# A change to a kernel

A Trainium2 kernel in raw Bass. Each change is traced through the code before it is run; then its result is given, and at the end why.

## The inputs

The reference program's inputs, by name, type and shape:

~~~text
L0_attn_x: float32 [2, 1024, 256]
L0_attn_W_qkv: float32 [768, 256]
L0_attn_b_qkv: float32 [768]
L0_attn_W_out: float32 [256, 256]
L0_attn_b_out: float32 [256]
L0_ffn_gate_w: float32 [16, 256]
L0_ffn_expert_up_w: float32 [16, 352, 256]
L0_ffn_expert_down_w: float32 [16, 256, 176]
L0_ffn_shared_up_w: float32 [704, 256]
L0_ffn_shared_down_w: float32 [256, 352]
L0_c: float32 [2, 256]
L0_wmod: float32 [256, 1536]
~~~

## The kernel

This version passes the check below. Parts that the changes do not touch are left out, as marked.

~~~python
from contextlib import ExitStack
import concourse.bass as bass
from concourse import mybir
F32 = mybir.dt.float32
BF16 = mybir.dt.bfloat16
ALU = mybir.AluOpType
ACT = mybir.ActivationFunctionType
AX = mybir.AxisListType
P = 128
B, S, H = 2, 1024, 256
NH, HD = 16, 16
T = B * S
KH = H // P
NT = T // P
CH = 512
NC = T // CH
TPC = CH // P
HG = 4
NG = NH // HG
NIT = B * NG
KT = S // P
EPS = 1e-5
SCALE = float(HD) ** -0.5
NEG = -1.0e30
F32R = mybir.dt.float32r
NE, EI = 16, 176
NGR, TOPG, TOPK = 4, 2, 4
EPG = NE // NGR
SI = 2 * EI
NSH = -(-SI // P)
NRT = NE * EI // P
NFT = NSH + NRT
WF = 2 * KH * P + H
CWRING = 2
CW_LAG = 4
WRING = 5
AHEAD = 2
assert NFT % WRING == 0 and NRT % CWRING == 0
CW_RUNS = [[(e, max(0, e * EI - i * P), min(P, (e + 1) * EI - i * P))
            for e in range(i * P // EI, ((i + 1) * P - 1) // EI + 1)] for i in range(NRT)]
def cw_count(i):
    return 16 * sum(len(CW_RUNS[k]) for k in range(i % CWRING, i + 1, CWRING))
ROUTE_STEPS = 24
SLOTS = 3
LAST_SLOT = (NIT - 1) % SLOTS
SLOT_ORDER = [i for i in range(SLOTS) if i != LAST_SLOT] + [LAST_SLOT]
EARLY_BYTES = 4 * (4 * KH * CH + 2 * CH + 2 * KH * 2 * H + 2 * KH * H + KH * 6 * H + 4 + H)
LATE_BYTES = 4 * (2 * KH * CH + TPC * H + B * KH * H + KH * NE + NE * NE + NGR * NGR
                  + TPC * (6 + 8 * NE + 3 * NGR + 2 * NGR * NGR + 2 * NE * NE)
                  + (CWRING + 1) * CH)
Q_PARTS = (0, 1, 2, 0, 1, 0)
K_PARTS = (0, 0, 0, 1, 1, 2)
NPR = len(Q_PARTS) * HD
NAUG = NPR + 3
STAGE_DMAS = S // CH + 1
PART_RUNS = (((0, 3, 0), (3, 2, 0), (5, 1, 0)), ((0, 3, 0), (3, 2, 1), (5, 1, 2)))
assert all(Q_PARTS[f + i] == p + i for f, n, p in PART_RUNS[0] for i in range(n))
assert all(K_PARTS[f + i] == p for f, n, p in PART_RUNS[1] for i in range(n))
ROWS = [(i, True, 0, (i + 1) * P) for i in range(TPC)]
for _i in range(TPC, KT):
    ROWS += [(_i, False, 0, CH), (_i, True, CH, (_i + 1) * P - CH)]
STEPS = [(qc, kt) for qc in range(S // CH) for kt in range(TPC * (qc + 1))]
NS = len(STEPS)
UNITS = len(ROWS) * HG
HEADS = NS * HG
EXP = 2
RING = 3
assert UNITS % RING == 0 and HEADS % RING == 0
assert len(ROWS) == NS
def on_diagonal(s):
    qc, kt = STEPS[s]
    return kt >= TPC * qc
EXTRA = 120
PRODUCTS_AFTER = HG - 1
def masked_before(s):
    return sum(HG // 2 for t in range(s) if on_diagonal(t))
NMASK = masked_before(NS)
def interleave():
    unit_cost = [w + 200 for _, _, _, w in ROWS for _ in range(HG)]
    head_cost = [CH - max(0, kt - TPC * qc) * P + EXTRA for qc, kt in STEPS for _ in range(HG)]
    order, u, units, heads = [], 0, 0, 0
    for p in range(HEADS):
        s = p // HG
        order.append(("scores", p))
        heads += head_cost[p]
        while u < UNITS and units * sum(head_cost) < heads * sum(unit_cost):
            order.append(("unit", u))
            units += unit_cost[u]
            u += 1
            if u == HG * TPC:
                order.append(("parts", 0))
        if p % HG == PRODUCTS_AFTER:
            order.append(("products", s - 1))
            if s == 1:
                order.append(("max", 1))
            if s == 3:
                order.append(("out", 1))
            if s == 6:
                order.append(("max", 0))
            if s == 8:
                order.append(("out", 0))
    assert u == UNITS and order.index(("parts", 0)) < order.index(("max", 0))
    return order
ORDER = interleave()
BACK = (7, 4)
LATE_TURN, LATE_ROOT, LATE_TURN2 = (0, 7), 3, 5
M_ORDER = (0, 2, 1, 3)
QK_RING = 3
PER = 3
OVER = PER * (4 * KH + 4)
LN2_STEPS = 2 * TPC + 2
STATS_AT, AGGR_AT, ROOT_AT, NORM_AT = 1, 2, 3, 4
TURN2_AT = (6, 8)
LOGITS_AT = 10
SOFTMAX_AT, EXP_AT, ROUTE_AT = 11, 12, 13
TURNW_AT = NFT - 1
PROJECT = {}
for _c, _f in ((2, 12), (3, 18)):
    PROJECT.update({_f: [("turn", _c, 0)], _f + 1: [("turn", _c, 1)], _f + 2: [("project", _c, 0)],
                    _f + 4: [("project", _c, 1)]})
def LATE_BANK(c, i):
    return i if c < S // CH else 7
def program(nc, x, wqk, bqk, wv, bv, wout, bout, cT, wmod, wgate, wffn, qkd, cwd, out):
    with ExitStack() as ctx:
        scope = [ctx]
        def sb(name, shape, dt):
            return scope[-1].enter_context(nc.sbuf_tensor(name, shape, dt))
        def sem(name):
            return ctx.enter_context(nc.semaphore(name))
        X = sb("X", [P, NT, H], F32)
        Wo = sb("Wo", [P, KH, H], F32)
        Bo = sb("Bo", [P, H], F32)
        cS = sb("cS", [P, KH, B], F32)
        cE = sb("cE", [P, 3, KH, B], F32)
        modT = sb("modT", [P, 10, B], F32)
        gbS, gbN, gbA = (sb(n, [P, KH, B], F32) for n in ("gbS", "gbN", "gbA"))
        gate = sb("gate", [P, B, H], F32)
        gbias = sb("gbias", [P, B, H], F32)
        ident = sb("ident", [P, P], F32)
        identb = sb("identb", [P, P], BF16)
        mask = sb("mask", [P, P], BF16)
        stats = sb("stats", [P, NT, 6], F32)
        mv = sb("mv", [P, NT, 2], F32)
        vare, rvar, rstd = (sb(n, [P, NT], F32) for n in ("vare", "rvar", "rstd"))
        stats2 = sb("stats2", [P, TPC, 6], F32)
        mv2 = sb("mv2", [P, TPC, 2], F32)
        vare2, rvar2, rstd2 = (sb(n, [P, TPC], F32) for n in ("vare2", "rvar2", "rstd2"))
        modC = sb("modC", [P, 6, NC], F32)
        AP = sb("AP", [P, 2, 3, 4, CH], BF16)
        PT = [AP[:, i] for i in range(2)]
        A = AP[:, :, :, :, :].rearrange("p i a m c -> p (i a m c)").bitcast(F32)[:, 0:NIT * CH].rearrange(
            "p (q t n d) -> p q t n d", n=NIT, q=S // CH, t=TPC)
        OT = [sb(f"OT{i}", [P, CH], F32) for i in range(2)]
        mxA = sb("mxA", [P, KT, HG], F32)
        mxB = sb("mxB", [P, TPC, HG], F32)
        mr = sb("mr", [P, HG, TPC], F32)
        MP = sb("MP", [P, 3, HG, TPC], BF16)
        MT = [sb(f"MT{i}", [3 * HG * TPC, P], BF16) for i in range(2)]
        R = sb("R", [P, TPC, HG], F32)
        tick = sb("tick", [P, NMASK], F32)
        early = ctx.enter_context(ExitStack())
        scope.append(early)
        hh = [sb(f"hh{i}", [P, KH, CH], F32R) for i in range(2)]
        hl = [sb(f"hl{i}", [P, KH, CH], F32R) for i in range(2)]
        Rq = [sb(f"Rq{i}", [P, CH], F32) for i in range(2)]
        Wqkh, Wqkl = (sb(n, [P, KH, 2 * H], F32R) for n in ("Wqkh", "Wqkl"))
        Wvh, Wvl = (sb(n, [P, KH, H], F32R) for n in ("Wvh", "Wvl"))
        Wm = sb("Wm", [P, KH, 6 * H], F32)
        Bqk = sb("Bqk", [P, 4], F32)
        Bv = sb("Bv", [P, H], F32)
        scope.pop().close()
        AT = sb("AT", [P, KH, CH], F32)
        xm = sb("xm", [P, TPC, H], F32)
        hv = sb("hv", [P, KH, CH], F32)
        Wog = sb("Wog", [P, B, KH, H], F32)
        Wg = sb("Wg", [P, KH, NE], F32)
        lower = sb("lower", [P, NE, NE], F32)
        lowg = sb("lowg", [P, NGR, NGR], F32)
        cwT = sb("cwT", [NE, CH], F32)
        cwb = [sb(f"cwb{i}", [P, CH], F32) for i in range(CWRING)]
        rt = {name: sb("rt_" + name, [P, TPC] + shape, F32) for name, shape in (
            ("max", []), ("sum", []), ("rec", []), ("logit", [NE]), ("exp", [NE]), ("score", [NE]), ("group", [NGR]),
            ("ggt", [NGR, NGR]), ("geq", [NGR, NGR]), ("grank", [NGR]),
            ("gsel", [NGR]), ("kept", [NE]), ("masked", [NE]), ("gt", [NE, NE]), ("eq", [NE, NE]),
            ("rank", [NE]), ("w", [NE]), ("wsum", []), ("weps", []), ("wrec", []), ("cw", [NE]))}
        pad = EARLY_BYTES - LATE_BYTES
        if pad > 0:
            sb("room", [P, pad // 4], F32)
        scope.append(ctx.enter_context(ExitStack()))
        Vall = sb("Vall", [P, NIT, KT, HG, 32], F32)
        Qs, Ks, Vst = {}, {}, {}
        for i in SLOT_ORDER:
            Qs[i] = sb(f"Qs{i}", [P, S // CH, HG, CH], BF16)
            Ks[i] = sb(f"Ks{i}", [P, HG, S], BF16)
            Vst[i] = sb(f"Vst{i}", [P, KT, HG * 32], F32)
        Pr = [sb(f"Pr{i}", [P, 2, CH], F32) for i in range(4)]
        raw = Qs[2][:, :, :, :].rearrange("p a j c -> p (a j c)").bitcast(F32)
        Wqk = raw[:, 0:KH * 2 * H].rearrange("p (k n) -> p k n", k=KH)
        Wv = raw[:, KH * 2 * H:KH * 3 * H].rearrange("p (k n) -> p k n", k=KH)
        cB = raw[:, KH * 3 * H:KH * 3 * H + KH * B * P].rearrange("p (k b n) -> p k b n", k=KH, b=B)
        xn = [Pr[i][:, :, :].rearrange("p a (t h) -> p (a t) h", h=H) for i in range(2)]
        Fq = [Pr[2 + m // 2][:, m % 2, :] for m in range(4)]
        gsgn, gneg, gabs = (Vst[i][:, 0:KT // 2, :].rearrange("p k (b h) -> p (k b h)", b=1).rearrange(
            "p (b h) -> p b h", b=B) for i in range(3))
        scope.pop().close()
        Wr = [sb(f"Wr{i}", [P, WF], F32) for i in range(WRING)]
        Wh = [sb(f"Wh{i}", [P, WF], F32R) for i in range(WRING)]
        Wl = [sb(f"Wl{i}", [P, WF], F32R) for i in range(WRING)]
        Hh = sb("Hh", [P, NC, KH, CH], F32R)
        Hl = sb("Hl", [P, NC, KH, CH], F32R)
        sg = [sb(f"sg{i}", [P, CH], F32) for i in range(2)]
        su = [sb(f"su{i}", [P, CH], F32) for i in range(2)]
        sw = [sb(f"sw{i}", [P, CH], F32) for i in range(2)]
        ah = [sb(f"ah{i}", [P, CH], F32R) for i in range(2)]
        al = [sb(f"al{i}", [P, CH], F32R) for i in range(2)]
        Ys = sb("Ys", [P, KH, CH], F32)
        allb = [ctx.enter_context(nc.psum_tensor(f"bank{i}", [P, CH], F32))[:, :] for i in range(8)]
        mbank, ebank, pvb, tb = allb[0:RING], allb[RING:2 * RING], allb[6], allb[7]
        x_in = [sem(f"x_in{c}") for c in range(NC)]
        c_in = sem("c_in")
        mod_in = sem("mod_in")
        qk_in = sem("qk_in")
        v_in = sem("v_in")
        w_in = sem("w_in")
        ident_done = sem("ident_done")
        const_done = sem("const_done")
        negc_exp = sem("negc_exp")
        silu_c = sem("silu_c")
        mod_ps = sem("mod_ps")
        mod_read = sem("mod_read")
        gate_ps = sem("gate_ps")
        gate_step = sem("gate_step")
        modC_done = sem("modC_done")
        ln_step = sem("ln_step")
        rstd_done = sem("rstd_done")
        xn_ready = sem("xn_ready")
        xnT_ps = sem("xnT_ps")
        hT_ready = sem("hT_ready")
        hT_low = sem("hT_low")
        wsplit_hi = sem("wsplit_hi")
        wsplit_lo = sem("wsplit_lo")
        qk_ps = sem("qk_ps")
        qk_read = sem("qk_read")
        parts_done = [sem(f"parts_done{i}") for i in range(B)]
        split_step = [sem(f"split_step{i}") for i in range(B)]
        parts_out = [sem(f"parts_out{i}") for i in range(2)]
        v_ps = sem("v_ps")
        v_read = sem("v_read")
        staged_v = [sem(f"staged_v{i}") for i in range(SLOTS)]
        staged = [sem(f"staged{i}") for i in range(SLOTS)]
        m_ps = sem("m_ps")
        m_red = sem("m_red")
        mp_step = sem("mp_step")
        mpT_ps = sem("mpT_ps")
        t_read = sem("t_read")
        aug_in = [[sem(f"aug_in{i}_{h}") for h in range(2)] for i in range(SLOTS)]
        e_ps = sem("e_ps")
        exp_done = sem("exp_done")
        masked = sem("masked")
        pv_done = sem("pv_done")
        xg_ready = sem("xg_ready")
        ot_ready = sem("ot_ready")
        oT_ps = sem("oT_ps")
        rec_done = sem("rec_done")
        aT_ps = sem("aT_ps")
        aT_ready = sem("aT_ready")
        y_ps = sem("y_ps")
        xb_ready = sem("xb_ready")
        wog_done = sem("wog_done")
        x1_ready = sem("x1_ready")
        out_done = sem("out_done")
        fconst = sem("fconst")
        ln2_step = sem("ln2_step")
        rstd2_done = sem("rstd2_done")
        xm_ready = sem("xm_ready")
        wg_in = sem("wg_in")
        x2T_ps = sem("x2T_ps")
        h2_ready = sem("h2_ready")
        h2_hi = sem("h2_hi")
        h2_split = sem("h2_split")
        logit_ps = sem("logit_ps")
        logit_read = sem("logit_read")
        rexp_done = sem("rexp_done")
        route_step = sem("route_step")
        cwT_ps = sem("cwT_ps")
        cwT_ready = sem("cwT_ready")
        w_raw = [sem(f"w_raw{i}") for i in range(WRING)]
        w_hi = sem("w_hi")
        w_lo = sem("w_lo")
        cw_out = sem("cw_out")
        cw_in = [sem(f"cw_in{i}") for i in range(CWRING)]
        silu_done = sem("silu_done")
        u_read = sem("u_read")
        u_ps = sem("u_ps")
        g_ps = sem("g_ps")
        hi_done = sem("hi_done")
        cwb_read = sem("cwb_read")
        a_ready = sem("a_ready")
        down_done = sem("down_done")
        y_read = sem("y_read")
        yT_ps = sem("yT_ps")
        fin_done = sem("fin_done")
        W_DMAS = 3
        N_CONST = 5 + SLOTS
        block = ctx.enter_context(nc.Block())
        def t_event(n, kind):
            last = isinstance(n, int) and n == NIT - 1
            return n * 4 + {"max1": 2, "out1": 3, "max0": 4, "out0": 4 if last else 5}[kind]
        def low_part(eng, ops, c):
            for k in range(KH):
                eng.wait_ge(hT_ready, 2 * (KH * c + k) + 2)
                ops.tensor_tensor(hl[c % 2][:, k, :], OT[k][:, :], hh[c % 2][:, k, :].bitcast(F32),
                                  ALU.subtract).then_inc(hT_low, 1)
        def aug(queue, slot, half):
            for part in range(3):
                queue.dma_start(
                    Qs[slot][NPR + part:NPR + part + 1, half, :, :].rearrange("o j (i q) -> o (j i) q", i=TPC),
                    MT[half][part * HG * TPC:(part + 1) * HG * TPC, :]
                ).then_inc(aug_in[slot][half], 16)
# ... lines 320 to 334 left out
        def attention(body):
            def place(n, k=0):
                return lambda d=0: ((n + d) % SLOTS, k + (n + d) // SLOTS)
            def run(eng):
                body(-1, place(-1), True, False)
                body(0, place(0), True, False)
                with eng.Fori(0, (NIT - 2) // SLOTS) as k:
                    for j in range(SLOTS):
                        body(k * SLOTS + (1 + j), place(1 + j, k), False, False)
                body(NIT - 1, place(NIT - 1), False, True)
            return run
        def attention_loads(body):
            def run(eng):
                body(-1, 2, False)
                with eng.Fori(0, (NIT - 2) // SLOTS) as k:
                    for j in range(SLOTS):
                        body(k * SLOTS + j, j, True)
                for n in (NIT - 2, NIT - 1):
                    body(n, n % SLOTS, False)
            return run
        def chunks(body):
            def run(eng):
                body(0, True, False)
                with eng.Fori(1, NC - 1) as c:
                    body(c, False, False)
                body(NC - 1, False, True)
            return run
        @block.sync
        def _(sp):
            def load_x(c):
                sp.dma_start(X[:, c * TPC:(c + 1) * TPC, :],
                             x[c * CH:(c + 1) * CH, :].rearrange("(t p) h -> p t h", p=P)).then_inc(x_in[c], 16)
# ... lines 367 to 379 left out
            def write_parts(c):
                for i in range(4):
                    write_tile(c, i)
            def write_tile(c, i):
                b, half, m = c // (S // CH), c % (S // CH), M_ORDER[i]
                sp.wait_ge(parts_done[b], 4 * half + i + 1)
                rows = qkd[m // KH, b, (m % KH) * P:(m % KH + 1) * P, :, half * CH:(half + 1) * CH]
                for first, count, part in PART_RUNS[m // KH]:
                    src = PT[c % 2][:, part:part + 1, m, :].broadcast_to([P, count, CH]) if m // KH else (
                        PT[c % 2][:, part:part + count, m, :])
                    sp.dma_start(rows[:, first:first + count, :], src).then_inc(parts_out[c % 2], 16)
            def stage(n, slot):
                q, k = (qkd[t].rearrange("b (g j d) i s -> (b g) (d i) j s", g=NG, j=HG)[bass.ds(n, 1)].rearrange(
                    "a d j s -> (a d) j s") for t in range(2))
                for half in range(S // CH):
                    sp.dma_start(Qs[slot][0:NPR, half, :, :], q[:, :, half * CH:(half + 1) * CH]).then_inc(staged[slot], 16)
                sp.dma_start(Ks[slot][0:NPR, :, :], k).then_inc(staged[slot], 16)
            def stage_values(n, slot):
                sp.dma_start(Vst[slot][:, :, :],
                             Vall[:, bass.ds(n, 1), :, :, :].rearrange("p a k j d -> p (a k) (j d)")).then_inc(staged_v[slot], 16)
# ... lines 400 to 451 left out
            def spread(c, f):
                i = f - NSH
                if i < 0:
                    return
                if not (isinstance(c, int) and c == 0 and i < CWRING):
                    sp.wait_ge(cwb_read, c * NRT + (i - CWRING + 1))
                for e, lo, hi in CW_RUNS[i]:
                    sp.dma_start(cwb[i % CWRING][lo:hi, :],
                                 cwd[e:e + 1, bass.ds(c * CH, CH)].broadcast_to([hi - lo, CH])).then_inc(cw_in[i % CWRING], 16)
            def store(c):
                sp.wait_ge(fin_done, c * 2 + 2)
                sp.dma_start(out[bass.ds(c * CH, CH), :].rearrange("(t p) h -> p t h", p=P),
                             X[:, bass.ds(c * TPC, TPC), :]).then_inc(out_done, 16)
# ... lines 465 to 541 left out
            def ffn(c):
                for f in range(NFT):
                    r = f % WRING
                    pool.wait_ge(w_hi, c * NFT + (f + 1))
                    if not (isinstance(c, int) and c == 0 and f < WRING):
                        pool.wait_ge(down_done, c * NFT + (f - WRING + 1))
                    nc.gpsimd.tensor_tensor(Wl[r][:, :], Wr[r][:, :], Wh[r][:, :].bitcast(F32), ALU.subtract).then_inc(w_lo, 1)
# ... lines 549 to 554 left out
        def _(act):
            act.wait_ge(c_in, 16)
            nc.scalar.activation(cE[:, 0], cS[:, :, :], ACT.Exp, scale=-1.0).then_inc(negc_exp, 1)
            def root_first(c):
                act.wait_ge(ln_step, LN2_STEPS * (c + 1))
                cols = slice(c * TPC, (c + 1) * TPC)
                nc.scalar.activation(rstd[:, cols], rvar[:, cols], ACT.Sqrt).then_inc(rstd_done, 1)
# ... lines 562 to 582 left out
            def round_tile(c, i):
                act.wait_ge(split_step[1], 2 * (4 * (c % (S // CH)) + i) + 1)
                nc.scalar.activation(PT[c % 2][:, 1, M_ORDER[i], :], Rq[i % 2][:, :], ACT.Copy).then_inc(split_step[1], 1)
# ... lines 586 to 605 left out
            def evict(o, qc):
                act.wait_ge(pv_done, (o - qc) * (NS // 2) + (TPC if qc == 0 else NS))
                if not (isinstance(o, int) and o < 2):
                    act.wait_ge(oT_ps, o - 1)
                nc.scalar.activation(OT[qc][:, :], pvb, ACT.Copy).then_inc(ot_ready, 1)
            def split_weights(c, f):
                r = f % WRING
                act.wait_ge(w_raw[r], c * (16 * (NFT // WRING)) + 16 * (f // WRING + 1))
                if not (isinstance(c, int) and c == 0 and f < WRING):
                    act.wait_ge(down_done, c * NFT + (f - WRING + 1))
                nc.scalar.activation(Wh[r][:, :], Wr[r][:, :], ACT.Copy).then_inc(w_hi, 1)
            def copy_out(c, k):
                act.wait_ge(aT_ps, KH * c + k + 1)
                if c:
                    act.wait_ge(y_ps, 2 * c)
                nc.scalar.activation(AT[:, k, :], allb[LATE_BANK(c, k)], ACT.Copy).then_inc(aT_ready, 1)
            def root(q):
                act.wait_ge(ln2_step, q * LN2_STEPS + LN2_STEPS)
                nc.scalar.activation(rstd2[:, :], rvar2[:, :], ACT.Sqrt).then_inc(rstd2_done, 1)
            def shift(q, k, bank):
                act.wait_ge(x2T_ps, q * KH + (k + 1))
                if isinstance(q, int) and q == 0:
                    act.wait_ge(modC_done, 4)
                else:
                    act.wait_ge(h2_split, q * KH)
                    act.wait_ge(logit_ps, q)
                nc.scalar.activation(hv[:, k, :], bank, ACT.Identity, scale=modC[:, 2 + k, bass.ds(q, 1)],
                                     bias=modC[:, k, bass.ds(q, 1)]).then_inc(h2_ready, 1)
            def exponential(q):
                act.wait_ge(route_step, q * ROUTE_STEPS + 2)
                nc.scalar.activation(rt["exp"][:, :, :], rt["logit"][:, :, :], ACT.Exp).then_inc(rexp_done, 1)
            def late(s):
                for c, at in enumerate(LATE_TURN):
                    if s == at:
                        for k in range(KH):
                            copy_out(c, k)
                if s == LATE_ROOT:
                    root(0)
                if s == LATE_TURN2:
                    for k in range(KH):
                        shift(0, k, allb[k])
                if s == LATE_TURN2 + 1:
                    exponential(0)
                if s >= NS - AHEAD:
# ... lines 650 to 677 left out
            def scale_out(c):
                act.wait_ge(down_done, c * NFT + NFT)
                if not (isinstance(c, int) and c == 0):
                    act.wait_ge(yT_ps, c * 2)
                for k in range(KH):
                    nc.scalar.activation(Ys[:, k, :], allb[5 + k], ACT.Copy,
                                         scale=modC[:, 4 + k, bass.ds(c, 1)]).then_inc(y_read, 1)
# ... lines 685 to 728 left out
            def normalise_tokens(c, dst):
                for t in range(c * TPC, (c + 1) * TPC):
                    nc.vector.tensor_scalar(dst[:, t - c * TPC, :], X[:, t, :], mv[:, t, 0:1], rstd[:, t:t + 1],
                                            ALU.subtract, ALU.mult).then_inc(xn_ready, 1)
# ... lines 733 to 741 left out
            def read_mod(n, bank):
                nc.vector.tensor_copy(modT[:, 4 * n:4 * n + 2, :],
                                      bank[:, 8 * n:8 * n + 4].rearrange("p (m b) -> p m b", b=B)).then_inc(mod_read, 1)
                nc.vector.tensor_scalar(modT[:, 4 * n + 2:4 * n + 4, :],
                                        bank[:, 8 * n + 4:8 * n + 8].rearrange("p (m b) -> p m b", b=B),
                                        1.0, None, ALU.add).then_inc(mod_read, 1)
            def row_maximum(n, u):
                i, diag, _, w = ROWS[u // HG]
                j = u % HG
                dve.wait_ge(m_ps, n * UNITS + (u + 1))
                dst = mxA[:, i, j:j + 1] if diag else mxB[:, i - TPC, j:j + 1]
                nc.vector.tensor_reduce(dst, mbank[u % RING][:, 0:w], AX.X, ALU.max).then_inc(m_red, 1)
# ... lines 754 to 757 left out
            def normalise_chunk(c):
                if c >= 2:
                    dve.wait_ge(xnT_ps, KH * (c - 1))
                dve.wait_ge(rstd_done, c + 1)
                normalise_tokens(c, xn[c % 2])
# ... lines 763 to 832 left out
            def max_copy(n, half, before):
                dve.wait_ge(mpT_ps, n * 2 + (half + 1))
                if before is not None:
                    dve.wait_ge(aug_in[before[0]][half], before[1] * 48 + 48)
                nc.vector.tensor_copy(MT[half][:, :], tb.bitcast(BF16)[0:3 * HG * TPC, 0:P]).then_inc(
                    t_read, 2 if before is None else 1)
            def normalise(o, n, qc):
                ps = tb.rearrange("p (t j d) -> p t j d", t=TPC, j=HG)
                dve.wait_ge(oT_ps, o + 1)
                nc.vector.reciprocal(R[:, :, :], ps[:, :, :, HD]).then_inc(rec_done, 1)
                dve.wait_ge(rec_done, o + 1)
                dst = A[:, qc, :, bass.ds(n, 1), :].rearrange("p t a (j d) -> p (t a) j d", j=HG)
                nc.vector.tensor_tensor(dst, ps[:, :, :, 0:HD],
                                        R[:, :, :].unsqueeze(3).broadcast_to([P, TPC, HG, HD]), ALU.mult).then_inc(t_read, 1)
            def residual(c, i):
                if c == 0 and i == 0:
                    dve.wait_ge(xb_ready, B)
                t = X[:, c * TPC + 2 * i:c * TPC + 2 * i + 2, :]
                nc.vector.tensor_tensor(t, t, gbias[:, c // (S // CH), :].unsqueeze(1).broadcast_to([P, 2, H]),
                                        ALU.add).then_inc(xg_ready, 1)
                dve.wait_ge(xg_ready, 2 * c + i + 1)
                dve.wait_ge(y_ps, 2 * c + i + 1)
                nc.vector.tensor_tensor(t, t, allb[LATE_BANK(c, i)].rearrange("p (t h) -> p t h", h=H),
                                        ALU.add).then_inc(x1_ready, 1)
            def tile_of(q, t):
                return X[:, bass.ds(q * TPC + t, 1), :].rearrange("p a h -> p (a h)")
            def statistics(q):
                if isinstance(q, int):
                    dve.wait_ge(x1_ready, 2 * q + 2)
                else:
                    dve.wait_ge(x1_ready, 2 * NC)
                for t in range(TPC):
                    nc.vector.bn_stats(stats2[:, t, :], tile_of(q, t)).then_inc(ln2_step, 1)
            def averages(q):
                k = q * LN2_STEPS
                if isinstance(q, int) and q == 0:
                    dve.wait_ge(ln2_step, TPC)
                for t in range(TPC):
                    nc.vector.bn_aggr(mv2[:, t, :], stats2[:, t, :]).then_inc(ln2_step, 1)
                dve.wait_ge(ln2_step, k + 2 * TPC)
                nc.vector.tensor_scalar(vare2[:, :], mv2[:, :, 1], EPS, None, ALU.add).then_inc(ln2_step, 1)
                dve.wait_ge(ln2_step, k + (2 * TPC + 1))
                nc.vector.reciprocal(rvar2[:, :], vare2[:, :]).then_inc(ln2_step, 1)
            def second_norm(q):
                dve.wait_ge(rstd2_done, q + 1)
                for t in range(TPC):
                    nc.vector.tensor_scalar(xm[:, t, :], tile_of(q, t), mv2[:, t, 0:1], rstd2[:, t:t + 1],
                                            ALU.subtract, ALU.mult).then_inc(xm_ready, 1)
            def split(q, k):
                dve.wait_ge(h2_ready, q * KH + (k + 1))
                hi, lo = (h[:, bass.ds(q, 1), k, :].rearrange("p a t -> p (a t)") for h in (Hh, Hl))
                nc.vector.tensor_copy(hi, hv[:, k, :]).then_inc(h2_hi, 1)
                dve.wait_ge(h2_hi, q * KH + (k + 1))
                nc.vector.tensor_tensor(lo, hv[:, k, :], hi.bitcast(F32), ALU.subtract).then_inc(h2_split, 1)
# ... lines 887 to 890 left out
                def step(op, *args, **kw):
                    if lo <= did[0] < hi:
                        if did[0] == 0:
                            dve.wait_ge(logit_ps, c + 1)
                        if did[0] == 2:
                            dve.wait_ge(rexp_done, c + 1)
                        if did[0] or not (isinstance(c, int) and c == 0):
                            dve.wait_ge(route_step, c * ROUTE_STEPS + did[0])
                        op(*args, **kw).then_inc(route_step, 1)
                    did[0] += 1
                def wide(ap, n):
                    return ap.unsqueeze(3).broadcast_to([P, TPC, ap.shape[2], n])
                def each(ap, n):
                    return ap.unsqueeze(2).broadcast_to([P, TPC, n])
                def other(ap):
                    n = ap.shape[2]
                    return ap.unsqueeze(2).broadcast_to([P, TPC, n, n])
# ... lines 908 to 940 left out
            def copy_weights(q, bank):
                dve.wait_ge(cwT_ps, q + 1)
                if not (isinstance(q, int) and q == 0):
                    dve.wait_ge(cw_out, q * 16)
                nc.vector.tensor_copy(cwT[:, :], bank[0:NE, 0:CH]).then_inc(cwT_ready, 1)
# ... lines 946 to 994 left out
            def finish(c, half):
                dve.wait_ge(yT_ps, c * 2 + (half + 1))
                t = X[:, bass.ds(c * TPC + 2 * half, 2), :]
                nc.vector.tensor_tensor(t, allb[BACK[half]].rearrange("p (t h) -> p t h", h=H), t, ALU.add).then_inc(fin_done, 1)
# ... lines 999 to 1054 left out
        def _(pe):
            def modulation(ms, n0, bank):
                for n, m in enumerate(ms):
                    for k in range(KH):
                        ins = nc.tensor.matmul(bank[:, (n0 + n) * B:(n0 + n + 1) * B], Wm[:, k, m * P:(m + 1) * P],
                                               cS[:, k, :], start=(k == 0), stop=(k == KH - 1))
                ins.then_inc(mod_ps, 1)
            def gate_rows():
                for b in range(B):
                    for k in range(KH):
                        ins = nc.tensor.matmul(allb[0][:, b * H:(b + 1) * H], cB[:, k, b, :],
                                               Wm[:, k, 2 * H:3 * H], start=(k == 0), stop=(k == KH - 1))
                ins.then_inc(gate_ps, 1)
            def turn(c):
                for k in range(KH):
                    n = KH * c + k
                    pe.wait_ge(xn_ready, TPC * (c + 1))
                    if n >= KH:
                        pe.wait_ge(hT_ready, 2 * (n - KH + 1))
                    for t in range(TPC):
                        ins = nc.tensor.transpose(allb[k][:, t * P:(t + 1) * P], xn[c % 2][:, t, k * P:(k + 1) * P], ident[:, :])
                    ins.then_inc(xnT_ps, 1)
            def score_unit(n, slot, u):
                i, diag, k0, w = ROWS[u // HG]
                j = u % HG
                if not (isinstance(n, int) and n == 0 and u < RING):
                    pe.wait_ge(m_red, n * UNITS + (u - RING + 1))
                if diag:
                    nc.tensor.matmul(mbank[u % RING][:, w - P:w], identb[:, :], mask[:, :], start=True, stop=False,
                                     skip_group_check=True)
                nc.tensor.matmul(mbank[u % RING][:, 0:w], Qs[slot][0:NPR, i // TPC, j, (i % TPC) * P:(i % TPC + 1) * P],
                                 Ks[slot][0:NPR, j, k0:k0 + w], start=not diag, stop=True,
                                 skip_group_check=True).then_inc(m_ps, 1)
# ... lines 1088 to 1141 left out
            def turn_max_waits(n, half, event):
                pe.wait_ge(mp_step, n * 9 + (9 if half else 4))
                if event is not None:
                    pe.wait_ge(t_read, event)
            def turn_max():
                nc.tensor.transpose(tb.bitcast(BF16)[0:3 * HG * TPC, 0:P],
                                    MP[:, :, :, :].rearrange("p a j i -> p (a j i)"), identb[:, :]).then_inc(mpT_ps, 1)
            def turn_out(o, qc, event):
                pe.wait_ge(ot_ready, o + 1)
                pe.wait_ge(t_read, event)
                for t in range(TPC):
                    ins = nc.tensor.transpose(tb[:, t * P:(t + 1) * P], OT[qc][:, t * P:(t + 1) * P], ident[:, :])
                ins.then_inc(oT_ps, 1)
# ... lines 1155 to 1169 left out
            def scores(n, slot, turn, p):
                s, j = p // HG, p % HG
                qc, kt = STEPS[s]
                q0 = max(0, kt - TPC * qc) * P
                if kt == 0 and j == 0:
                    pe.wait_ge(aug_in[slot][qc], turn * 48 + 48)
                if not (isinstance(n, int) and n == 0 and p < RING):
                    pe.wait_ge(exp_done, n * (EXP * HEADS) + EXP * (p - RING + 1))
                nc.tensor.matmul(ebank[p % RING][:, 0:CH - q0], Ks[slot][0:NAUG, j, kt * P:(kt + 1) * P],
                                 Qs[slot][0:NAUG, qc, j, q0:CH], start=True, stop=True).then_inc(e_ps, 1)
            def turn_attention(c, k):
                b, qc = c // (S // CH), c % (S // CH)
                for t in range(TPC):
                    src = A[:, qc, t, b * NG + 2 * k:b * NG + 2 * k + 2, :].rearrange("p g d -> p (g d)")
                    ins = nc.tensor.transpose(allb[LATE_BANK(c, k)][:, t * P:(t + 1) * P], src, ident[:, :])
                ins.then_inc(aT_ps, 1)
            def project(c, i, tiles=(0, 1)):
                pe.wait_ge(aT_ready, KH * (c + 1))
                if c == 0 and i == 0:
                    pe.wait_ge(wog_done, B * KH)
                for u in tiles:
                    t = 2 * i + u
                    for k in range(KH):
                        ins = nc.tensor.matmul(allb[LATE_BANK(c, i)][:, u * H:(u + 1) * H], AT[:, k, t * P:(t + 1) * P],
                                               Wog[:, c // (S // CH), k, :], start=(k == 0), stop=(k == KH - 1))
                if 1 in tiles:
                    ins.then_inc(y_ps, 1)
            def turn2(q, k, bank):
                pe.wait_ge(xm_ready, q * TPC + TPC)
                for t in range(TPC):
                    ins = nc.tensor.transpose(bank[:, t * P:(t + 1) * P], xm[:, t, k * P:(k + 1) * P], ident[:, :])
                ins.then_inc(x2T_ps, 1)
            def logits(q, bank):
                pe.wait_ge(h2_ready, q * KH + KH)
                for t in range(TPC):
                    for k in range(KH):
                        ins = nc.tensor.matmul(bank[:, t * NE:(t + 1) * NE], hv[:, k, t * P:(t + 1) * P],
                                               Wg[:, k, :], start=(k == 0), stop=(k == KH - 1))
                ins.then_inc(logit_ps, 1)
            def turn_weights(q, bank):
                pe.wait_ge(route_step, q * ROUTE_STEPS + ROUTE_STEPS)
                for t in range(TPC):
                    ins = nc.tensor.transpose(bank[0:NE, t * P:(t + 1) * P], rt["cw"][:, t, :], ident[:, :])
                ins.then_inc(cwT_ps, 1)
            def late(p):
                s, j = p // HG, p % HG
                if p == 0:
                    pe.wait_ge(m_red, NIT * UNITS)
                for c, at in enumerate(LATE_TURN):
                    if s == at and j < KH:
                        if c and j == 0:
                            pe.wait_ge(route_step, 2)
                        turn_attention(c, j)
                    if s == at + 1:
                        project(c, j // 2, (j % 2,))
                if s == LATE_TURN2 and j < KH:
                    turn2(0, j, allb[j])
                if s == LATE_TURN2 + 1 and j == 0:
                    pe.wait_ge(wg_in, 16)
                    logits(0, allb[0])
# ... lines 1230 to 1277 left out
                        def part(h):
                            return h[:, bass.ds(c, 1), k, :].rearrange("p a t -> p (a t)")
# ... lines 1280 to 1298 left out
            def turn_back(c, half):
                pe.wait_ge(y_read, c * 2 + 2)
                if half == 0:
                    if not (isinstance(c, int) and c == NC - 1):
                        pe.wait_ge(cwT_ready, c + 2)
                elif not (isinstance(c, int) and c == 0):
                    pe.wait_ge(fin_done, c * 2)
                for t in range(2):
                    for m in range(KH):
                        ins = nc.tensor.transpose(allb[BACK[half]][:, t * H + m * P:t * H + (m + 1) * P],
                                                  Ys[:, m, (2 * half + t) * P:(2 * half + t + 1) * P], ident[:, :])
                ins.then_inc(yT_ps, 1)
# ... lines 1311 to 1360 left out
def kernel(**inputs):
# ... lines 1362 to 1364 left out
    def kmajor(w):
        w = np.asarray(w).T
        return np.ascontiguousarray(w.reshape(w.shape[0] // 128, 128, w.shape[1]).transpose(1, 0, 2))
# ... lines 1368 to 1383 left out
    def tiles(gate, upw, downw):
        n = -(-gate.shape[0] // 128)
        room = ((0, n * 128 - gate.shape[0]), (0, 0))
        g, u, d = (np.pad(a, room).reshape(n, 128, 256) for a in (gate, upw, downw.T))
        g, u = (a.reshape(n, 128, 2, 128).transpose(0, 3, 2, 1).reshape(n, 128, 256) for a in (g, u))
        return np.concatenate([g, u, d], axis=2)
# ... lines 1390 to 1395 left out
    for name, a in arrays.items():
        a = np.ascontiguousarray(a)
        maps["in_" + name] = a
        args.append(nc.dram_tensor("in_" + name, a.shape, mybir.dt.from_np(a.dtype), kind="ExternalInput").ap())
    args.append(nc.dram_tensor("qk_parts", (2, B, H, len(Q_PARTS), S), BF16, kind="Internal").ap())
    args.append(nc.dram_tensor("routing_weights", (NE, T), F32, kind="Internal").ap())
    args.append(nc.dram_tensor("out", (T, H), F32, kind="ExternalOutput").ap())
# ... lines 1403 to 1406 left out
~~~

## The check

Each version is built for the chip and then run in the instruction-level simulator with its race detector on. The run must end, and the outputs must be finite and agree with the reference within bounds. A version can fail by a data race, a semaphore race, a deadlock, NaN or inf, wrong values, a read of memory that it has not written, or a refusal by the build. The simulator fills memory that was never written with NaN and refuses most reads of bytes that still belong to an earlier tile. The race detector takes semaphore waits and drains, with what follows from them, as order. Queue order serves between TensorE's matmuls and transposes, except in the row-tile case below; on another engine it does not order a compute instruction's write after an earlier compute instruction's read, whatever the distance. It also counts as data races, when nothing orders them, two engines on one PSUM bank and 32-partition quadrant, reads included; two matmuls from different row tiles of one tiling mode into one bank and quadrant; and two Pool instructions in which different Q7 cores both read or both write the same 16 partitions, the cores being counted from each operand's start partition. A wait on an engine's compute instruction covers its earlier compute instructions. Most reads of SBUF or PSUM bytes last written under another tensor's name are refused, padding included.

## Change 1, to the kernel above

~~~diff
--- before.py
+++ after.py
@@ -103,7 +103,7 @@
     return order
 ORDER = interleave()
 BACK = (7, 4)
-LATE_TURN, LATE_ROOT, LATE_TURN2 = (0, 7), 3, 5
+LATE_TURN, LATE_ROOT, LATE_TURN2 = (0, 7), 4, 6
 M_ORDER = (0, 2, 1, 3)
 QK_RING = 3
 PER = 3
~~~

### Trace

1. The diff has one hunk and one line. `LATE_ROOT` goes from 3 to 4 and `LATE_TURN2` from 5 to 6, while `LATE_TURN` stays `(0, 7)`. Printed readers are ACT `late` (`root(0)`, `shift(0, k, allb[k])`, `exponential(0)` at `LATE_TURN2 + 1`) and PE `late` (`turn2(0, j, allb[j])`, `logits(0, allb[0])` at `LATE_TURN2 + 1`). These touch banks 0 and 1, `hv`, `xm`, `rstd2`, and the semaphores `x2T_ps`, `h2_ready`, `logit_ps`, `rexp_done` and `route_step`. No shape or allocation changes.

2. Numbers. S=1024 and CH=512, so `STEPS` has 4 + 8 = 12 entries: NS=12, HG=4, HEADS=48. `late(p)` uses s=p//4 and j=p%4. Step 6 is p=24..27 and step 7 is p=28..31. `LATE_BANK(1, i)` is i, since 1 < S // CH = 2.

3. The root. `root(0)` waits for `ln2_step` at `0 * LN2_STEPS + LN2_STEPS` = 2·4+2 = 10. Those come from `statistics(0)` (4) and `averages(0)` (4+1+1), which wait for `x1_ready` 2. That needs `project(0, 0)` and `project(0, 1)` at s=1. Is moving the root to s=4 harmful? It reads `rvar2`, covered by the wait for 10, and `second_norm(0)` waits for `rstd2_done` 1. A later place in ACT's queue leaves that order intact on the printed lines. The DVE body that places `second_norm` is left out.

4. `turn2` at s=6. At p=24 and p=25 PE waits for `xm_ready` 4, then transposes into banks 0 and 1. Who used them last? `project(0, i)` wrote them at s=1 and `residual(0, i)` read them before incrementing `x1_ready`. `xm_ready` 4 follows `statistics(0)`'s wait for `x1_ready` 2 through the root and `second_norm`, so the banks are free. ACT `shift(0, k, ...)` at s=6 waits for `x2T_ps` k+1 before reading. This part closes on those waits.

5. `logits` was at s=6, ahead of the second attention turn at s=7. It now lands at s=7, j=0, the same p=28 as that turn. Which is issued first? In PE `late` the loop `for c, at in enumerate(LATE_TURN)` stands above `if s == LATE_TURN2 + 1 and j == 0`. At p=28 the loop passes c=0 (neither `at` 0 nor `at + 1` 1 is s), then takes c=1, at=7:
   - `if c and j == 0: pe.wait_ge(route_step, 2)`
   - `turn_attention(1, 0)`
   
   Only afterwards come `pe.wait_ge(wg_in, 16)` and `logits(0, allb[0])`.

6. Can `route_step` reach 2 without those logits? In `step`, `if did[0] == 0: dve.wait_ge(logit_ps, c + 1)` precedes the first `op(...).then_inc(route_step, 1)`. For c=0 this wait is for `logit_ps` 1. The second step waits for `route_step` 1. So 2 needs both steps, and both stand behind `logit_ps` 1.

7. Can `logit_ps` reach 1 from elsewhere? The printed increment is `ins.then_inc(logit_ps, 1)` in `logits`, and the q=0 call is the one at p=28. Could a left-out part of `route` raise `route_step` by another route? The printed wait `dve.wait_ge(route_step, c * ROUTE_STEPS + did[0])` makes the count equal the steps already done, so an extra increment would break its meaning. `turn_weights` likewise expects exactly `q * ROUTE_STEPS + ROUTE_STEPS` = 24 for q=0.

8. The circle is therefore: PE at p=28 waits for `route_step` 2; DVE's first routing step waits for `logit_ps` 1; `logits(0, allb[0])` is later in the same PE stream as the blocked wait. A sequencer does not run past its own wait, so the matmuls that would release it are never issued. With the old value 5, `logits` went out at p=24, four head positions before the wait at p=28, and the circle was absent.

9. ACT meets the stall too. At s=7 `copy_out(1, 0)` waits for `aT_ps` 3, which `turn_attention(1, 0)` would supply after PE's wait. `exponential(0)` follows it and waits for `route_step` 2. Neither engine holds an increment that could free PE.

10. Would a race come earlier? The second turn of bank 0 would overwrite what `shift` reads, but `route_step` 2 guards it, and nothing past that wait runs. Steps 3 and 4 found no unordered access before p=28. The DVE placement inside `body` is left out, yet no placement of routing steps avoids `logit_ps` 1.

11. Weighing: the one fault found is the wait circle at p=28, independent of timing and of the data. The forecast is that PE, DVE and ACT stop during the last attention iteration, and the deadlock is reported before any output comparison.

Verdict before the run: it deadlocks (chance of passing: 2 in 100).

### Result

The version deadlocked.

~~~text
DeadlockException: Deadlock detected!
simulate(): machine quiescent with 27 timeline(s) still parked — deadlock:
  core 0 I-1208: parked on SemWait { wait: SyncWait { sync_type: semaphore, id: 154, ant_name: Some("exp_done"), wait_mode: sem_ge_imm, wait_value: Some(740), wait_reg: None }, receive_overhead_ns: 35 }
  core 0 I-2543: parked on SemWait { wait: SyncWait { sync_type: semaphore, id: 153, ant_name: Some("e_ps"), wait_mode: sem_ge_imm, wait_value: Some(366), wait_reg: None }, receive_overhead_ns: 4 }
  core 0 I-319: parked on SemWait { wait: SyncWait { sync_type: semaphore, id: 188, ant_name: Some("w_hi"), wait_mode: sem_ge_imm, wait_value: Some(1), wait_reg: None }, receive_overhead_ns: 0 }
[cut]
~~~

## Trying a fix

Step 8's circle holds PE at head 28. The message fits: `e_ps` 366 = 7·48 + 30 awaits head 29, and `exp_done` 740 = 7·96 + 2·34 awaits heads through 33. The message is cut, so PE's line is unseen. The second turn must follow `logits` again.

~~~diff
--- before.py
+++ after.py
@@ -104,5 +104,5 @@
 ORDER = interleave()
 BACK = (7, 4)
-LATE_TURN, LATE_ROOT, LATE_TURN2 = (0, 7), 4, 6
+LATE_TURN, LATE_ROOT, LATE_TURN2 = (0, 8), 4, 6
 M_ORDER = (0, 2, 1, 3)
 QK_RING = 3
~~~

`logits` goes out at head 28 and the `route_step` 2 wait moves to head 32, so DVE can take the two routing steps first. `project(1, ...)` moves to step 9, still before `NS - AHEAD` = 10. Banks, waits and counts stay as they were. The risk is a left-out DVE placement that fixes a step by number or meets the later residual out of order, though likely the constants carry it along. Chance of passing: 83 in 100.

The patched version passed the check.

The run confirms that logits at step 7 ahead of the `route_step` 2 wait at step 8 end the deadlock; the patched version was not run on a chip. It cures the fault without adding order or a wait. The change's later root and `turn2` stay, but the second turn and its projection move one step later. The forecast guessed at DVE's left-out placement; the pass shows only that this one works.

## Why change 1 failed

A wait must not depend on an increment that stands later in its own engine's stream. The rule comes from the code: `logits` raises `logit_ps` on PE, and PE's own wait stood in front of it. Before the change, logits at p=24 came ahead of the wait at p=28. A chip would hang too (not run); the Trainium skill, "Debugging Trainium Hangs", lists unsatisfiable waits as a cause.

The trace in hindsight. The forecast was right. Steps 5, 6 and 8 decided it, and the recount agrees.

Step 9 is doubtful: "ACT meets the stall too. At s=7 `copy_out(1, 0)` waits for `aT_ps` 3". The count 3 is right, but the message likely shows ACT parked earlier, waiting for the score of head 29. ACT's placement of `late` is left out, so that step rested on an unseen line.

Step 10 left the DVE placement open. In the patched version PE awaits `route_step` 2 at p=32, likely before it issues the score of head 33. The pass therefore suggests that DVE's first two routing steps do not stand behind the exponential of head 33. No second fault showed.

To carry over. When a schedule constant moves work within one engine's stream, list in issue order every wait from the old position to the new one, and check that none needs, directly or through other engines, an increment issued later in that stream. In `late`, work with equal head positions is issued in the order of the blocks in the code.
